# A change to a kernel

A Trainium2 kernel in Tile. Each change is traced through the code before it is run; then its result is given, and at the end why.

## The inputs

From the reference program:

~~~python
kernel_name = 'mk_conv_preact_d4_conv_nchw128_3cdb8c'
~~~

The reference program's inputs, by name, type and shape:

~~~text
x: float32 [2, 128, 56, 56]
L0_conv_w_qkv: float32 [384, 128]
L0_conv_w_proj: float32 [128, 128]
L0_conv_b_proj: float32 [128]
L0_conv_ln_g: float32 [128]
L0_conv_ln_b: float32 [128]
L1_conv_weight: float32 [128, 128, 3, 3]
L1_conv_bias: float32 [128]
L2_conv_router_w: float32 [512, 8]
L2_conv_w1: float32 [8, 512, 2048]
L2_conv_w2: float32 [8, 1024, 512]
L3_conv_f_in_w: float32 [512, 128]
L3_conv_f_conv_w: float32 [256, 4]
L3_conv_f_conv_b: float32 [256]
L3_conv_f_xproj_w: float32 [40, 256]
L3_conv_f_dt_w: float32 [256, 8]
L3_conv_f_dt_b: float32 [256]
L3_conv_f_Alog: float32 [256, 16]
L3_conv_f_D: float32 [256]
L3_conv_f_out_w: float32 [128, 256]
L3_conv_b_in_w: float32 [512, 128]
L3_conv_b_conv_w: float32 [256, 4]
L3_conv_b_conv_b: float32 [256]
L3_conv_b_xproj_w: float32 [40, 256]
L3_conv_b_dt_w: float32 [256, 8]
L3_conv_b_dt_b: float32 [256]
L3_conv_b_Alog: float32 [256, 16]
L3_conv_b_D: float32 [256]
L3_conv_b_out_w: float32 [128, 256]
L3_conv_fuse_w: float32 [128, 256]
L3_conv_ln_w: float32 [128]
L3_conv_ln_b: float32 [128]
~~~

## The kernel

This version passes the check below. Parts that the changes do not touch are left out, as marked.

~~~python
from contextlib import ExitStack
import concourse.bass as bass
import concourse.tile as tile
from concourse import mybir
from concourse.masks import make_identity
from concourse._compat import with_exitstack
F32 = mybir.dt.float32
AF = mybir.ActivationFunctionType
ALU = mybir.AluOpType
AX = mybir.AxisListType
PSUM = bass.MemoryType.PSUM
EXP_LN = "natural_log_exp_and_others"
# ... lines 13 to 19 left out
T = 112
NT = BLK // T
class Net:
    def __init__(self, ctx, tc, a):
        self.tc, self.nc, self.a = tc, tc.nc, a
        nc = self.nc
        self.const = ctx.enter_context(tc.tile_pool(name="const", bufs=1))
        self.small = ctx.enter_context(tc.tile_pool(name="small", bufs=3))
# ... lines 28 to 45 left out
        self.eps = self.const.tile([P, 1], F32, name="eps")
        nc.gpsimd.memset(self.eps, 1e-5)
        self.ones = self.const.tile([1, T], F32, name="ones")
        nc.gpsimd.memset(self.ones, 1.0)
    def inverse_root(self, out, v):
        nc = self.nc
        n, m = out.shape
        ve = self.small.tile([P, NT], F32, name="ir_v", tag="ir_v")[:n, :m]
        t = self.small.tile([P, NT], F32, name="ir_t", tag="ir_t")[:n, :m]
        nc.vector.tensor_scalar_add(ve, v, 1e-5)
        nc.scalar.activation(t, ve, AF.Ln)
        nc.scalar.activation(out, t, AF.Exp, scale=-0.5)
        nc.vector.tensor_mul(t, ve, out)
        nc.vector.scalar_tensor_tensor(t, t, -0.5, out, ALU.mult, ALU.mult)
        nc.vector.scalar_tensor_tensor(out, t, 1.5, out, ALU.add, ALU.mult)
# ... lines 61 to 68 left out
    def take_stats(self, b, k):
        if k == 0:
            self.stats[b] = self.small.tile([P, NBLK, 6], F32, name=f"st{b}", tag=f"st{b}")
        self.nc.vector.bn_stats(self.stats[b][:, k, :], self.xb(b, k))
    def group_norm(self, b, pool, tag):
        nc, small = self.nc, self.small
        mv = small.tile([P, 2], F32, name="gn_mv", tag="gn_mv")
        nc.vector.bn_aggr(mv, self.stats[b].rearrange("p k s -> p (k s)"))
        ps = pool.tile([P, 512], F32, name="gn_ps", tag=tag)
        nc.tensor.matmul(ps[:, 0:1], self.group, mv[:, 0:1], start=True, stop=True)
        mean = small.tile([P, 1], F32, name="gn_mean", tag="gn_mean")
        nc.vector.tensor_copy(mean, ps[:, 0:1])
        d = small.tile([P, 1], F32, name="gn_d", tag="gn_d")
        nc.vector.tensor_sub(d, mv[:, 0:1], mean)
        q = small.tile([P, 1], F32, name="gn_q", tag="gn_q")
        nc.vector.scalar_tensor_tensor(q, d, d, mv[:, 1:2], ALU.mult, ALU.add)
        ps2 = pool.tile([P, 512], F32, name="gn_ps2", tag=tag)
        nc.tensor.matmul(ps2[:, 0:1], self.group, q, start=True, stop=True)
        rstd = small.tile([P, 1], F32, name="gn_rstd", tag="gn_rstd")
        self.inverse_root(rstd, ps2[:, 0:1])
        return mean, rstd
    def normed(self, out, in_, mean_rstd):
        self.nc.vector.tensor_scalar(out, in_, mean_rstd[0], mean_rstd[1], ALU.subtract, ALU.mult)
# ... lines 92 to 96 left out
    def layer_norm_onto(self, y, gain, bias, x, work, pool, tag):
        nc, small = self.nc, self.small
        st = small.tile([T, NT, 6], F32, name="ln_st", tag="ln_st")
        mv = small.tile([T, NT, 2], F32, name="ln_mv", tag="ln_mv")
        for t in range(NT):
            nc.vector.bn_stats(st[:, t, :], y[:, t, :])
            nc.vector.bn_aggr(mv[:, t, :], st[:, t, :])
        rstd = small.tile([T, NT], F32, name="ln_rstd", tag="ln_rstd")
        self.inverse_root(rstd, mv[:, :, 1])
        yn = work.tile([T, NT, P], F32, name="ln_yn", tag="ln_yn")
        for t in range(NT):
            nc.vector.tensor_scalar(
                yn[:, t, :], y[:, t, :], mv[:, t, 0:1], rstd[:, t : t + 1], ALU.subtract, ALU.mult
            )
        ps = pool.tile([P, 512], F32, name="ln_ps", tag=tag)
        for t in range(NT):
            nc.tensor.transpose(ps[:, t * T : (t + 1) * T], yn[:, t, :], self.ident[:T, :T])
        z = work.tile([P, BLK], F32, name="ln_z", tag="ln_z")
        nc.scalar.activation(z, ps[:, :BLK], AF.Identity, bias=bias, scale=gain)
        nc.gpsimd.tensor_add(x, x, z)
def agent_attention(net, wide=None, conv=None):
    tc, nc, a = net.tc, net.nc, net.a
    heads, hd, agents, side = 4, 32, 49, 7
    scale = hd**-0.5
    tiles = [(m, min(P, N - m)) for m in range(0, N, P)]
    with ExitStack() as ctx:
# ... lines 123 to 158 left out
        def queries(b):
            xn = image[b]
            sums = net.small.tile([P, side, side], F32, name="ag_sum", tag="ag_sum")
            nc.vector.tensor_reduce(
                sums, xn.rearrange("p (a r s q) -> p a s r q", a=side, r=8, s=side), AX.XY, ALU.add
# ... lines 164 to 186 left out
            for k in range(NBLK):
                et = work.tile([2 * agents, 2, BLK], F32, name="et", tag="et", bufs=1)
                e_ps = sc_ps.tile([P, 2, 512], F32, name="e_ps", tag="sc")
                for half in range(2):
# ... lines 191 to 198 left out
                    mx = net.small.tile([T, 2 * heads], F32, name="a_mx", tag="a_mx")
# ... lines 200 to 202 left out
                    nc.scalar.activation(e, e, AF.Exp, scale=scale)
                    sm = net.small.tile([T, 2 * heads], F32, name="a_sm", tag="a_sm")
                    nc.vector.tensor_reduce(sm, e, AX.X, ALU.add)
                    nc.vector.reciprocal(sm, sm)
                    en = work.tile(shape, F32, name="a_en", tag="a_en")
                    nc.gpsimd.tensor_tensor(en, e, sm.unsqueeze(2).to_broadcast(shape), ALU.mult)
# ... lines 209 to 218 left out
                for p in range(2):
# ... lines 220 to 223 left out
                    nc.scalar.mul(qs[b, p][:, k * BLK : (k + 1) * BLK], q_ps[:, :BLK], scale)
# ... lines 225 to 253 left out
        def maxima(b, p, k):
            q = qs[b, p]
            nmx = net.small.tile([T, NT, 2], F32, name="nmx", tag="nmx")
            for t in range(NT):
                t0 = k * BLK + t * T
                part = net.small.tile([T, 2, NBLK], F32, name="mx_part", tag="mx_part")
                for m in range(NBLK):
                    sc = sc_ps.tile([P, 2, 512], F32, name="sc_a", tag="sc")
                    for j in range(2):
                        nc.tensor.matmul(
                            sc[:T, j, :BLK],
                            q[:, t0 : t0 + T],
                            ks[b, 2 * p + j][:, m * BLK : (m + 1) * BLK],
                            start=True,
                            stop=True,
                        )
                    nc.vector.tensor_reduce(part[:, :, m], sc[:T, :, :BLK], AX.X, ALU.max)
                nc.vector.tensor_reduce(nmx[:, t, :], part, AX.X, ALU.max, negate=True)
            row = ps.tile([P, 512], F32, name="row_ps", tag="mm")
            for j in range(2):
                r = slice(64 * j + hd, 64 * j + hd + 1)
                for t in range(NT):
                    nc.tensor.matmul(
                        row[r, t * T : (t + 1) * T], nmx[:, t, j : j + 1], net.ident[:T, :T], start=True, stop=True
                    )
                nc.vector.tensor_copy(q[r, k * BLK : (k + 1) * BLK], row[r, :BLK])
        def attend(b, p, k):
            q = qs[b, p]
            cols = slice(k * BLK, (k + 1) * BLK)
            if p == 0 and k == 0:
                atts[b] = work.tile([P, N], F32, name=f"att{b}", tag="att", bufs=1)
            av = ps.tile([P, 512], F32, name="av", tag="av")
            for i, (m, size) in enumerate(tiles):
                sc = sc_ps.tile([P, 2, 512], F32, name="sc_b", tag="sc")
                for j in range(2):
                    nc.tensor.matmul(
                        sc[:size, j, :BLK], ks[b, 2 * p + j][:, m : m + size], q[:, cols], start=True, stop=True
                    )
                ex = work.tile([P, 2, BLK], F32, name="ex", tag="ex", bufs=2)
                nc.scalar.activation(ex[:size], sc[:size, :, :BLK], AF.Exp)
                for j in range(2):
                    nc.tensor.matmul(
                        av[64 * j : 64 * j + 64, :BLK],
                        va[:size, i, 2 * p + j, :],
                        ex[:size, j, :],
                        start=i == 0,
                        stop=i == len(tiles) - 1,
                    )
            for j in range(2):
                h = 2 * p + j
                rec = work.tile([P, BLK], F32, name="rec", tag="rec")
                r = slice(h * hd, (h + 1) * hd)
                nc.vector.reciprocal(rec[r, :], av[64 * j + hd : 64 * j + 2 * hd, :BLK])
                nc.vector.tensor_tensor(atts[b][r, cols], av[64 * j : 64 * j + hd, :BLK], rec[r, :], ALU.mult)
        def project(b, k):
            y = ps.tile([P, 512], F32, name="y_ps", tag="mm")
            y3 = y[:T, :].rearrange("t (n c) -> t n c", c=P)
            for t in range(NT):
                t0 = k * BLK + t * T
                nc.tensor.matmul(y3[:, t, :], net.ones, bp, start=True, stop=False)
                nc.tensor.matmul(y3[:, t, :], atts[b][:, t0 : t0 + T], wpt, start=False, stop=True)
            net.layer_norm_onto(y3, ln_g, ln_b, net.xb(b, k), work, ps, "mm")
            net.take_stats(b, k)
        blocks = [(b, p, k) for b in range(NB) for p in range(2) for k in range(NBLK)]
        for i in range(len(blocks) + 1):
            if i < len(blocks):
                b, p, k = blocks[i]
                if p == 0 and k == 0:
                    normalized(b)
                    queries(b)
                if k == 0:
                    keys(b, p)
                maxima(b, p, k)
            if i > 0:
                b, p, k = blocks[i - 1]
                if p == 0 and k == 0:
                    values(b)
                attend(b, p, k)
                if p == 1:
                    project(b, k)
    return []
def short_attention(net, wide, conv):
    tc, nc, a = net.tc, net.nc, net.a
    heads, hd, agents, side = 4, 32, 49, 7
    scale = hd**-0.5
# ... lines 339 to 345 stand in the diff
        ps = ctx.enter_context(tc.tile_pool(name="l0_ps", bufs=3, space=PSUM))
        def bank(name):
            t = ps.tile([P, 2, 512], F32, name=name, tag="sc")
            return t[:, 0, :]
        class Banks:
            def tile(self, shape, dtype, name, tag):
                return bank(name)
        banks = Banks()
        w = one.tile([P, 3, P], F32, name="w_qkv")
        nc.gpsimd.dma_start(w, a["L0_conv_w_qkv"].rearrange("(s o) c -> o s c", o=P))
        wp = one.tile([P, P], F32, name="w_proj")
        nc.gpsimd.dma_start(wp, a["L0_conv_w_proj"])
        bp = one.tile([T, P], F32, name="b_proj")
        nc.gpsimd.dma_start(bp, a["L0_conv_b_proj"].rearrange("(o c) -> o c", o=1).to_broadcast([T, P]))
        ln_g, ln_b = net.column("L0_conv_ln_g"), net.column("L0_conv_ln_b")
        wk = one.tile([P, P], F32, name="wk")
        net.transposed(wk, w[:, 1, :], banks, "mm")
        wv = one.tile([P, P], F32, name="wv")
        net.transposed(wv, w[:, 2, :], banks, "mm")
        wpt = one.tile([P, P], F32, name="wpt")
        net.transposed(wpt, wp, banks, "mm")
        full = one.tile([P, P], F32, name="full")
        nc.gpsimd.memset(full, 1.0)
        ends = one.tile([P, 2, NB, NBLK], F32, name="ends")
        asum = one.tile([T, NB, NBLK, 4 * heads], F32, name="asum")
        taps = conv.loads(one.tile([P, N], F32, name="cw", tag="k1")[:, : 9 * P], bank)
        class Image:
            pass
        images = []
        for b in range(NB):
            m = Image()
            m.b = b
            m.xn = one.tile([P, PAD * PAD], F32, name=f"xn{b}", tag=f"xn{b}")[:, :N]
            m.va = one.tile([P, len(tiles), P], F32, name=f"va{b}")
            m.sums = one.tile([P, side, side], F32, name=f"ag_sum{b}")
            m.agbd = one.tile([P, heads, agents], F32, name=f"agbd{b}")
            nc.gpsimd.memset(m.agbd, 0.0)
            m.agt = one.tile([2 * agents, 2, P], F32, name=f"agt{b}")
            m.g = one.tile([P, na], F32, name=f"g{b}")
            images.append(m)
        def stats(m, k):
            net.take_stats(m.b, k)
        def norm(m):
            m.norm = net.group_norm(m.b, banks, "mm")
        def spread(m, k):
            cols = slice(k * BLK, (k + 1) * BLK)
            if m is images[0] and k % 2 == 0:
                if k == 0:
                    m.shift = net.small.tile([P, 1], F32, name="xn_shift", tag="xn_shift")
                    nc.vector.scalar_tensor_tensor(m.shift, m.norm[0], -1.0, m.norm[1], ALU.mult, ALU.mult)
                nc.scalar.activation(m.xn[:, cols], net.xb(m.b, k), AF.Identity, bias=m.shift, scale=m.norm[1])
            else:
                net.normed(m.xn[:, cols], net.xb(m.b, k), m.norm)
            nc.vector.tensor_reduce(
                m.sums[:, k, :], m.xn[:, cols].rearrange("p (r s q) -> p s r q", r=8, s=side), AX.XY, ALU.add
            )
        def agents_of(m):
            flat = m.agbd.rearrange("p h a -> p (h a)")
            for h in range(heads):
                rows = slice(h * hd, (h + 1) * hd)
                nc.vector.tensor_scalar_mul(
                    m.agbd[rows, h, :], m.sums.rearrange("p a s -> p (a s)")[rows, :], 1.0 / 64.0
                )
        def agent_products(m):
            g_ps = ps.tile([P, 2, 512], F32, name="g_ps", tag="sc")
            flat = m.agbd.rearrange("p h a -> p (h a)")
            nc.tensor.matmul(g_ps[:, 0, :na], w[:, 0, :], flat, start=True, stop=True)
            for p in range(2):
                pair = m.agbd[:, 2 * p : 2 * p + 2, :].rearrange("p h a -> p (h a)")
                nc.tensor.transpose(g_ps[: 2 * agents, 1, p * P : (p + 1) * P], pair, net.ident)
            def fetch():
                nc.scalar.copy(m.g, g_ps[:, 0, :na])
                nc.scalar.copy(m.agt.rearrange("c p d -> c (p d)"), g_ps[: 2 * agents, 1, : 2 * P])
            return fetch
        def keys(m, k):
            if k == 0:
                m.k = one.tile([P, N], F32, name=f"k{m.b}", tag=f"k{m.b}")
            cols = slice(k * BLK, (k + 1) * BLK)
            k_ps = bank("k_ps")
            nc.tensor.matmul(k_ps[:, :BLK], wk, m.xn[:, cols], start=True, stop=True)
# ... lines 426 to 438 left out
        class Block:
            def __init__(self, m, k):
                self.m, self.k = m, k
            def q_scores(self):
                m = self.m
                s_ps = ps.tile([P, 2, 512], F32, name="s_ps", tag="sc")
                for i in range(NT):
# ... lines 446 to 452 left out
                return lambda: nc.scalar.activation(e2, s_ps[:T, :, : 2 * na], AF.Exp, scale=scale)
            def q_softmax(self):
                sm = asum[:, self.m.b, self.k, :]
                nc.vector.tensor_reduce(sm, self.e, AX.X, ALU.add)
                inv = net.small.tile([T, 4 * heads], F32, name="a_inv", tag="a_inv")
                nc.vector.reciprocal(inv, sm)
                nc.gpsimd.tensor_tensor(
                    self.e, self.e, inv.unsqueeze(2).to_broadcast([T, 4 * heads, agents]), ALU.mult
                )
            def q_turn(self):
                e_ps = ps.tile([P, 2, 512], F32, name="e_ps", tag="sc")
                for i in range(NT):
# ... lines 465 to 472 left out
                return lambda: nc.scalar.copy(self.et, e_ps[: 2 * agents, :, :BLK])
            def q_mix(self):
                q_ps = bank("q_ps")
                for p in range(2):
                    nc.tensor.matmul(q_ps[:, :BLK], self.m.agt[:, p, :], self.et[:, p, :], start=p == 0, stop=p == 1)
                self.q = work.tile([P, BLK], F32, name="q", tag="q")
                return lambda: nc.scalar.copy(self.q, q_ps[:, :BLK])
            def score(self, i):
                at, size = tiles[i]
                if i == 0:
                    self.ex, self.total, self.far = {}, None, None
                ex = work.tile([P, heads, BLK], F32, name="ex", tag="ex", bufs=5)
                self.ex[i] = ex
                for g in range(2):
                    sc = ps.tile([P, 2, 512], F32, name="sc", tag="sc")
                    for j in range(2):
                        rows = slice((2 * g + j) * hd, (2 * g + j + 1) * hd)
                        nc.tensor.matmul(
                            sc[:size, j, :BLK], self.m.k[rows, at : at + size], self.q[rows, :], start=True, stop=True
                        )
                    nc.scalar.activation(ex[:size, 2 * g : 2 * g + 2, :], sc[:size, :, :BLK], AF.Exp, scale=scale)
                if i in FAR:
                    if i == FAR[1]:
                        self.far = work.tile([P, heads, BLK], F32, name="ex_far", tag="ex_far", bufs=1)
                        nc.gpsimd.tensor_add(self.far, self.ex[FAR[0]], ex)
                    elif i != FAR[0]:
                        nc.gpsimd.tensor_add(self.far, self.far, ex)
                else:
                    near = [n for n in range(i) if n not in FAR]
                    if len(near) == 1:
                        self.total = work.tile([P, heads, BLK], F32, name="ex_sum", tag="ex_sum")
                        nc.vector.tensor_add(self.total, self.ex[near[0]], ex)
                    elif near:
                        nc.vector.tensor_add(self.total[:size], self.total[:size], ex[:size])
                if i == JOIN:
                    nc.vector.tensor_add(self.total, self.total, self.far)
            def average(self, i):
                at, size = tiles[i]
                if i == 0:
                    self.av = ps.tile([P, 512], F32, name="av", tag="av", bufs=1)
                for h in range(heads):
                    rows = slice(h * hd, (h + 1) * hd)
                    nc.tensor.matmul(
                        self.av[rows, :BLK],
                        self.m.va[:size, i, rows],
                        self.ex[i][:size, h, :],
                        start=i == 0,
                        stop=i == STEPS - 1,
                    )
                if i == STEPS - 1:
                    def fetch():
                        self.att = work.tile([P, BLK], F32, name="att", tag="att")
                        nc.scalar.copy(self.att, self.av[:, :BLK])
                    return fetch
            def sum_up(self):
                self.den = ps.tile([P, 512], F32, name="den", tag="den", bufs=1)
                for h in range(heads):
                    rows = slice(h * hd, (h + 1) * hd)
                    nc.tensor.matmul(
                        self.den[rows, :BLK], full[:, rows], self.total[:, h, :], start=True, stop=True
                    )
            def divide(self):
                rec = work.tile([P, BLK], F32, name="rec", tag="rec", bufs=1)
                nc.vector.reciprocal(rec, self.den[:, :BLK])
                nc.vector.tensor_mul(self.att, self.att, rec)
                nc.vector.tensor_reduce(ends[:, 0, self.m.b, self.k : self.k + 1], rec, AX.X, ALU.max)
                nc.vector.tensor_reduce(ends[:, 1, self.m.b, self.k : self.k + 1], rec, AX.X, ALU.min)
            def project(self):
                y_ps = bank("y_ps")
                for t in range(NT):
                    nc.tensor.matmul(
                        y_ps[:T, t * P : (t + 1) * P], self.att[:, t * T : (t + 1) * T], wpt, start=True, stop=True
                    )
                self.y = work.tile([T, NT, P], F32, name="y", tag="y")
                return lambda: nc.scalar.copy(self.y.rearrange("t n c -> t (n c)"), y_ps[:T, :])
            def measure(self):
                nc.vector.tensor_tensor(self.y, self.y, bp.unsqueeze(1).to_broadcast([T, NT, P]), ALU.add)
                st = net.small.tile([T, NT, 6], F32, name="ln_st", tag="ln_st")
                self.mv = net.small.tile([T, NT, 2], F32, name="ln_mv", tag="ln_mv")
                for t in range(NT):
# ... lines 553 to 561 stand in the diff
                        self.y[:, t, :],
                        self.mv[:, t, 0:1],
                        rstd[:, t : t + 1],
                        ALU.subtract,
                        ALU.mult,
                    )
            def turn_back(self):
                z_ps = bank("z_ps")
                for t in range(NT):
                    nc.tensor.transpose(z_ps[:, t * T : (t + 1) * T], self.y[:, t, :], net.ident[:T, :T])
                def fetch():
                    z = work.tile([P, BLK], F32, name="z", tag="z", bufs=1)
                    nc.scalar.activation(z, z_ps[:, :BLK], AF.Identity, bias=ln_b, scale=ln_g)
                    x = net.xb(self.m.b, self.k)
                    nc.gpsimd.tensor_add(x, x, z)
                return fetch
            def restat(self):
                net.take_stats(self.m.b, self.k)
        def do(stage):
            fetch = stage()
            if fetch:
                fetch()
        blocks = [Block(m, k) for m in images for k in range(NBLK)]
        def opening(m):
            todo = [lambda k=k: stats(m, k) for k in range(NBLK)]
            todo.append(lambda: norm(m))
            for k in range(NBLK):
                todo += [lambda k=k: spread(m, k), lambda k=k: keys(m, k)]
            todo += [lambda: agents_of(m), lambda: agent_products(m)]
            if m is images[0]:
                first = [getattr(blocks[0], ahead[i]) for i in sorted(ahead)]
                v = values_of(m)
                todo += [v[0], first[0], v[1], v[2], first[1], v[3], first[2], v[4], first[3]]
            else:
                todo += values_of(m)
            return todo
# ... lines 598 to 606 stand in the diff
        }
        ahead = {9: "q_scores", 11: "q_softmax", 15: "q_turn", 18: "q_mix"}
        rest = values_of(images[0])[5:] + taps + opening(images[1])
        E = mybir.EngineType
        with tc.manual_schedule(engines={E.PE, E.Activation, E.DVE}):
            nc.scalar.preload_act_table_set(EXP_LN)
            late = None
            for stage in opening(images[0]):
                fetch = stage()
                if late:
                    late()
                late = fetch
            late()
            fetches, waiting = [], []
            prev = None
            for n, blk in enumerate(blocks):
                if n == len(blocks) - 2:
                    pad = one.tile([P, PAD * PAD], F32, name="pad0", tag="xn0")
                    rest = [lambda: conv.norm(0, banks, "mm")]
                    rest += [lambda k=k: conv.pad(0, pad, k) for k in range(NBLK)]
                for i in range(STEPS):
                    for f in fetches:
                        f()
                    fetches = []
                    blk.score(i)
                    waiting.append((blk, i))
                    quota = 0 if i == 1 else 2 if i == 3 else 1
                    if n == 0 and i == 0:
                        quota = 0
                    for _ in range(quota):
                        if len(waiting) > 1:
                            who, at = waiting.pop(0)
                            fetches.append(who.average(at))
                    if i == 2 and prev:
                        prev.sum_up()
                    stage = None
                    if i in after and prev:
                        stage = getattr(prev, after[i])
                    elif i in ahead and n + 1 < len(blocks):
                        stage = getattr(blocks[n + 1], ahead[i])
                    elif rest and (i > 2 or n == 0):
                        stage = rest.pop(0)
                    if stage:
                        fetches.append(stage())
                    fetches = [f for f in fetches if f]
                prev = blk
            assert not rest
            while waiting:
                who, at = waiting.pop(0)
                fetches.append(who.average(at))
            prev.sum_up()
            for f in fetches:
# ... lines 659 to 665 stand in the diff
                conv.block(0, k, pad, bank("conv_ps"))
                if k < len(tail) and tail[k] and fetch:
                    fetch()
            bad = net.small.tile([P, 4], F32, name="bad", tag="bad")
            nc.vector.memset(bad, 0.0)
            worst = net.small.tile([P, 4], F32, name="worst", tag="worst")
            aflat = asum.rearrange("t b k h -> t (b k h)")
            for n, (v, op, cmp, limit) in enumerate(
                (
                    (ends[:, 0].rearrange("p b k -> p (b k)"), ALU.max, ALU.is_gt, 1e20),
                    (ends[:, 1].rearrange("p b k -> p (b k)"), ALU.min, ALU.is_lt, 1e-30),
                    (aflat, ALU.max, ALU.is_gt, 1e30),
                    (aflat, ALU.min, ALU.is_lt, 1e-20),
                )
            ):
                size = v.shape[0]
                nc.vector.tensor_reduce(worst[:size, n : n + 1], v, AX.X, op)
                nc.vector.tensor_single_scalar(bad[:size, n : n + 1], worst[:size, n : n + 1], limit, cmp)
            total = net.small.tile([P, 1], F32, name="bad_sum", tag="bad_sum")
            nc.vector.tensor_reduce(total, bad, AX.X, ALU.add)
            w_ps = bank("w_ps")
            nc.tensor.matmul(w_ps[0:1, 0:1], full[:, 0:1], total, start=True, stop=True)
            nc.vector.tensor_single_scalar(wide, w_ps[0:1, 0:1], 0.5, ALU.is_gt)
    return [0]
PAD = HW + 2
class Conv3x3:
    def __init__(self, net, keep):
        self.net = net
        self.wt = keep.tile([P, 9, P], F32, name="cwt")
        self.bias = net.column("L1_conv_bias")
        self.norms = {}
    def loads(self, raw, bank):
        net, nc = self.net, self.net.nc
        w = raw.rearrange("f (c k) -> f c k", k=9)
        nc.gpsimd.dma_start(w, net.a["L1_conv_weight"].rearrange("f c i j -> f c (i j)"))
        def turn(some):
            ps = bank("cw_ps")
            for n, k in enumerate(some):
                nc.tensor.transpose(ps[:, n * P : (n + 1) * P], w[:, :, k], net.ident)
            to = self.wt[:, some[0] : some[-1] + 1, :].rearrange("c k f -> c (k f)")
            return lambda: nc.scalar.copy(to, ps[:, : len(some) * P])
        return [lambda some=some: turn(some) for some in (range(0, 4), range(4, 8), range(8, 9))]
    def norm(self, b, ps, tag):
        self.norms[b] = self.net.group_norm(b, ps, tag)
    def pad(self, b, pad, k):
        nc = self.net.nc
        p3 = pad.rearrange("c (h w) -> c h w", w=PAD)
        r0 = 1 + k * ROWS
        edges = [p3[:, r0 : r0 + ROWS, 0], p3[:, r0 : r0 + ROWS, PAD - 1]]
        if k == 0:
            edges.append(p3[:, 0, :])
        if k == NBLK - 1:
            edges.append(p3[:, PAD - 1, :])
        for edge in edges:
            nc.gpsimd.memset(edge, 0.0)
        self.net.normed(
            p3[:, r0 : r0 + ROWS, 1 : PAD - 1],
            self.net.xb(b, k).rearrange("c (h w) -> c h w", w=HW),
            self.norms[b],
        )
    def block(self, b, k, pad, acc):
        net, nc = self.net, self.net.nc
        p3 = pad.rearrange("c (h w) -> c h w", w=PAD)
        for n in range(9):
            i, j = divmod(n, 3)
            nc.tensor.matmul(
                acc[:, :BLK].rearrange("f (r w) -> f r w", w=HW),
                self.wt[:, n, :],
                p3[:, k * ROWS + i : k * ROWS + i + ROWS, j : j + HW],
                start=n == 0,
                stop=n == 8,
            )
        nc.vector.scalar_tensor_tensor(net.xb(b, k), acc[:, :BLK], self.bias, net.xb(b, k), ALU.add, ALU.add)
        net.take_stats(b, k)
SLOTS = 128
TILES = 32
class PatchExperts:
    def __init__(self, net, keep):
        self.net, self.keep = net, keep
        self.experts, self.hidden = 8, 1024
# ... lines 746 to 752 left out
    def route(self, dram, wpool, conv):
        net, nc, a = self.net, self.net.nc, self.net.a
# ... lines 755 to 760 left out
        with tc.tile_pool(name="l2_route", bufs=1) as one, tc.tile_pool(
            name="l2_route_ps", bufs=2, space=PSUM
        ) as ps:
# ... lines 764 to 772 left out
            nc.vector.tensor_reduce(four, net.ident.rearrange("p (q e) -> p e q", q=4), AX.X, ALU.add)
# ... lines 774 to 778 left out
            before = one.tile([T, T], F32, name="before")
# ... lines 780 to 799 left out
            nc.gpsimd.tensor_scalar(floor, count_to[:, :most], float(SLOTS), 0.0, ALU.mult, ALU.add)
# ... lines 801 to 805 left out
            def patches(b):
# ... lines 807 to 842 left out
                for n in range(2):
# ... lines 844 to 846 left out
                    nc.vector.tensor_tensor(hot, hot, rank.unsqueeze(1).to_broadcast(here), ALU.mult)
                    nc.vector.tensor_reduce(lead[:, some], hot, AX.X, ALU.max)
                    nc.vector.tensor_tensor(hot, hot, wide(lead), ALU.is_equal)
                    if n == 0:
                        nc.vector.scalar_tensor_tensor(
# ... lines 852 to 855 left out
                            ALU.mult,
                            ALU.add,
# ... lines 858 to 873 left out
            nc.scalar.activation(share[1], share[1], AF.Exp)
# ... lines 875 to 887 left out
            nc.vector.tensor_tensor_scan(
# ... lines 889 to 892 left out
                ALU.mult,
                ALU.add,
# ... lines 895 to 903 left out
            nc.vector.tensor_reduce(tiles, over, AX.X, ALU.add)
            ends = one.tile([P, experts], F32, name="ends")
            nc.vector.tensor_tensor_scan(ends, every_e(net, one, experts), tiles, 0.0, ALU.mult, ALU.add)
# ... lines 907 to 917 left out
            nc.vector.tensor_reduce(whose, past, AX.X, ALU.add)
# ... lines 919 to 925 left out
            nc.vector.tensor_tensor(
# ... lines 927 to 929 left out
                ALU.add,
            )
            nc.vector.tensor_tensor(slot, slot, start[:T].unsqueeze(1).to_broadcast(shape), ALU.add)
# ... lines 933 to 938 left out
            for n, room in enumerate(rooms):
                is_slot = room[:T, : nt * SLOTS].rearrange("t (n s) -> t n s", s=SLOTS)
                what = room[:T, nt * SLOTS : nt * (SLOTS + 2 * TILES)].rearrange("t (n h j) -> t n h j", h=2, j=TILES)
                nc.vector.tensor_tensor(hots[n], hots[n], slot, ALU.mult)
                at = one.tile([T, nt], F32, name=f"at{n}")
                nc.vector.tensor_reduce(at, hots[n], AX.X, ALU.add)
# ... lines 945 to 952 left out
                nc.vector.scalar_tensor_tensor(low, tile_f, -float(SLOTS), at, ALU.mult, ALU.add)
# ... lines 954 to 960 left out
                nc.vector.tensor_tensor(
                    what[:, :, 1, :], what[:, :, 0, :], share[n].unsqueeze(2).to_broadcast(by_tile), ALU.mult
                )
                nc.vector.tensor_tensor(
                    what[:, :, 0, :], what[:, :, 0, :], token.unsqueeze(2).to_broadcast(by_tile), ALU.mult
# ... lines 966 to 996 left out
        net, nc, a = self.net, self.net.nc, self.net.a
# ... lines 998 to 1064 left out
        before = last
# ... lines 1066 to 1075 left out
    def combine(self, b, gathered, bank):
        net, nc = self.net, self.net.nc
        half = self.half
        for k in range(self.nt // NB):
# ... lines 1080 to 1092 left out
            for q in range(4):
                xv = self.place(b, q)[:, r0 : r0 + T // half, :]
                nc.vector.tensor_tensor(
                    xv, xv, tp[:, q * T : (q + 1) * T].rearrange("c (h w) -> c h w", w=half), ALU.add
# ... lines 1097 to 1104 left out
class MambaWeights:
    def __init__(self, net, one, nat, bank):
# ... lines 1107 to 1112 left out
            def tile(self, shape, dtype, name, tag):
                return bank(name)
# ... lines 1115 to 1120 left out
        for n, d in enumerate("fb"):
# ... lines 1122 to 1160 left out
            nc.scalar.activation(w.A, w.A, AF.Exp)
            nc.vector.tensor_scalar(w.A, w.A, 1e-28, -1.0, ALU.max, ALU.mult)
# ... lines 1163 to 1183 left out
def mamba_pair(net, out, wts, combine):
# ... lines 1185 to 1199 left out
    with ExitStack() as ctx:
# ... lines 1201 to 1214 left out
        def arrive(b):
            combine(b, gathered, wide_bank)
            mean, rstd = net.group_norm(b, ps, "mm")
            both_of = work.tile([P, 2], F32, name=f"norm{b}", tag=f"norm{b}", bufs=1)
            nc.vector.scalar_tensor_tensor(both_of[:, 0:1], mean, -1.0, rstd, ALU.mult, ALU.mult)
            nc.vector.tensor_copy(both_of[:, 1:2], rstd)
# ... lines 1221 to 1224 left out
        class Block:
# ... lines 1226 to 1228 left out
            def norm(self):
                self.xn = pads[(self.b * NBLK + self.k) % 2]
                scale, shift = norms[self.b]
                nc.scalar.activation(
# ... lines 1233 to 1235 left out
                    bias=shift,
                    scale=scale,
# ... lines 1238 to 1256 left out
            def measure(self):
                st = net.small.tile([T, NT, 6], F32, name="ln_st", tag="ln_st")
                self.mv = net.small.tile([T, NT, 2], F32, name="ln_mv", tag="ln_mv")
                for t in range(NT):
                    nc.vector.bn_stats(st[:, t, :], self.y[:, t, :])
                for t in range(NT):
                    nc.vector.bn_aggr(self.mv[:, t, :], st[:, t, :])
            def root(self):
                t = net.small.tile([T, NT], F32, name="ln_t", tag="ln_t")
                self.rstd = net.small.tile([T, NT], F32, name="ln_rstd", tag="ln_rstd")
                nc.scalar.activation(t, self.mv[:, :, 1], AF.Ln, bias=net.eps[:T])
                nc.scalar.activation(self.rstd, t, AF.Exp, scale=-0.5)
            def newton(self):
                t = net.small.tile([T, NT], F32, name="ln_t", tag="ln_t")
                v = net.small.tile([T, NT], F32, name="ln_v", tag="ln_v")
                self.shift = net.small.tile([T, NT], F32, name="ln_shift", tag="ln_shift")
                nc.gpsimd.tensor_scalar(v, self.mv[:, :, 1], -0.5, -0.5e-5, ALU.mult, ALU.add)
                nc.gpsimd.tensor_mul(t, v, self.rstd)
                nc.gpsimd.tensor_mul(t, t, self.rstd)
                nc.gpsimd.tensor_scalar(t, t, 1.0, 1.5, ALU.mult, ALU.add)
                nc.gpsimd.tensor_mul(self.rstd, self.rstd, t)
                nc.gpsimd.tensor_mul(t, self.mv[:, :, 0], self.rstd)
                nc.gpsimd.tensor_scalar(self.shift, t, -1.0, 0.0, ALU.mult, ALU.add)
            def normalize(self):
                for t in range(NT):
                    nc.scalar.activation(
# ... lines 1283 to 1285 left out
                        bias=self.shift[:, t : t + 1],
                        scale=self.rstd[:, t : t + 1],
                    )
            def turn_back(self):
                z_ps = mm("z_ps")
                for t in range(NT):
                    nc.tensor.transpose(z_ps[:, t * T : (t + 1) * T], self.y[:, t, :], net.ident[:T, :T])
                def fetch():
                    z = self.room[:, :BLK]
                    nc.scalar.activation(z, z_ps[:, :BLK], AF.Identity, bias=ln_b, scale=ln_w)
# ... lines 1296 to 1300 left out
        class Half:
# ... lines 1302 to 1304 left out
            def conv(self, m):
# ... lines 1306 to 1318 left out
                return lambda: nc.scalar.activation(
                    self.xc[:, m, :], pm[:, :BLK], AF.Identity, bias=w.conv_b[:, m : m + 1]
# ... lines 1321 to 1352 left out
            def step(self, m):
# ... lines 1354 to 1358 left out
                bias = self.w.dt_b[:, m : m + 1]
                def fetch():
                    nc.scalar.activation(self.e[:, m, :], pm[:, :BLK], AF.Abs, bias=bias)
                    nc.scalar.activation(self.dt[:, m, :], pm[:, :BLK], AF.Relu, bias=bias)
                return fetch
            def exps(self):
                self.u = work.tile([P, 2, BLK], F32, name="sp_u", tag="sp_u", bufs=1)
                nc.scalar.activation(self.e, self.e, AF.Exp, scale=-1.0)
                nc.scalar.activation(self.u, self.e, AF.Identity, bias=1.0)
            def error(self):
                nc.vector.scalar_tensor_tensor(self.e, self.u, 1.0, self.e, ALU.subtract, ALU.subtract)
            def log(self):
                nc.scalar.activation(self.u, self.u, AF.Ln)
# ... lines 1372 to 1392 left out
            def decay(self, u):
                j, m = self.unit(u)
                self.dA[u] = ps.tile([P, 1024], F32, name="dA", tag="dA", bufs=2)
                for r in range(2):
                    nc.scalar.activation(
                        self.dA[u][:, r * BLK : (r + 1) * BLK],
                        self.dt2[:, m, r, :],
                        AF.Exp,
                        scale=self.w.A[:, j, 2 * m + r : 2 * m + r + 1],
                    )
            def push(self, u):
# ... lines 1404 to 1406 left out
                nc.gpsimd.tensor_tensor(
                    self.dBu[u], self.dtu2[:, m], self.B[:, j, :].unsqueeze(1).to_broadcast(shape), ALU.mult
# ... lines 1409 to 1415 left out
            def scan(self, u):
# ... lines 1417 to 1424 left out
                nc.vector.tensor_tensor_scan(hf, af, bf, 0.0, ALU.mult, ALU.add)
                if m == 1:
                    shape = [P, 4, BLK]
                    h4 = h.rearrange("p m r t -> p (m r) t")
                    if self.by_pool(u):
                        c = self.C[:, self.w.pooled.index(j), :].unsqueeze(1).to_broadcast(shape)
                        nc.gpsimd.tensor_tensor(h4, h4, c, ALU.mult)
                    else:
                        c = self.c_ps[:, :BLK].unsqueeze(1).to_broadcast(shape)
                        nc.vector.tensor_tensor(h4, h4, c, ALU.mult)
# ... lines 1435 to 1462 left out
        for n, blk in enumerate(blocks):
# ... lines 1464 to 1519 left out
            book(at + 8, blk.measure)
            book(at + 9, blk.root)
# ... lines 1522 to 1577 left out
def layers(tc, a, out, wide, attention):
    with ExitStack() as ctx:
        net = Net(ctx, tc, a)
        keep = ctx.enter_context(tc.tile_pool(name="keep2", bufs=1, side="right"))
        with tc.tile_pool(name="l1_keep", bufs=1) as taps:
# ... lines 1583 to 1587 left out
            with tc.tile_pool(name="l2_w", bufs=2) as wpool:
                with tc.tile_pool(name="l1_ps", bufs=2, space=PSUM) as ps, tc.tile_pool(name="l1", bufs=2) as nat:
# ... lines 1590 to 1607 left out
                with tc.tile_pool(name="l2_work", bufs=2, reuse_waits="tile") as work, tc.tile_pool(
# ... lines 1609 to 1639 left out
~~~

## The check

Each version is built for the chip and then run in the instruction-level simulator with its race detector on. The run must end, and the outputs must be finite and agree with the reference within bounds. A version can fail by a data race, a semaphore race, a deadlock, NaN or inf, wrong values, a read of memory that it has not written, or a refusal by the build. The simulator fills memory that was never written with NaN and refuses most reads of bytes that still belong to an earlier tile. Tile gives a tile its slot at its first write; tiles of one tag take their slots in the order in which the code first writes them, while other ready work may be reordered; a deadlock over slots is found when the kernel is built.

## Change 1, to the kernel above

~~~diff
--- before.py
+++ after.py
@@ -339,7 +339,7 @@
     na = heads * agents
     tiles = [(m, min(P, N - m)) for m in range(0, N, P)]
     STEPS = len(tiles)
-    FAR, JOIN = (0, 1, 3, 5, 7, 9, 13, 15), 19
+    FAR, JOIN = (0, 1, 3, 5, 7, 9, 11, 13), 20
     with ExitStack() as ctx:
         one = ctx.enter_context(tc.tile_pool(name="l0_one", bufs=1))
         work = ctx.enter_context(tc.tile_pool(name="l0_work", bufs=2))
@@ -553,9 +553,17 @@
                     nc.vector.bn_stats(st[:, t, :], self.y[:, t, :])
                 for t in range(NT):
                     nc.vector.bn_aggr(self.mv[:, t, :], st[:, t, :])
+            def root(self):
+                t = net.small.tile([T, NT], F32, name="ln_t", tag="ln_t")
+                self.rstd = net.small.tile([T, NT], F32, name="ln_rstd", tag="ln_rstd")
+                nc.scalar.activation(t, self.mv[:, :, 1], AF.Ln, bias=net.eps[:T])
+                nc.scalar.activation(self.rstd, t, AF.Exp, scale=-0.5)
             def normalize(self):
-                rstd = net.small.tile([T, NT], F32, name="ln_rstd", tag="ln_rstd")
-                net.inverse_root(rstd, self.mv[:, :, 1])
+                rstd = self.rstd
+                t = net.small.tile([T, NT], F32, name="ln_t", tag="ln_t")
+                nc.vector.scalar_tensor_tensor(t, self.mv[:, :, 1], 1e-5, rstd, ALU.add, ALU.mult)
+                nc.vector.scalar_tensor_tensor(t, t, -0.5, rstd, ALU.mult, ALU.mult)
+                nc.vector.scalar_tensor_tensor(rstd, t, 1.5, rstd, ALU.add, ALU.mult)
                 for t in range(NT):
                     nc.vector.tensor_scalar(
                         self.y[:, t, :],
@@ -598,9 +606,10 @@
         def values_of(m):
             return [lambda i=i: values(m, i) for i in range(0, len(tiles), 4)]
         after = {
-            4: "divide",
+            3: "divide",
             7: "project",
-            10: "measure",
+            8: "measure",
+            10: "root",
             12: "normalize",
             14: "turn_back",
             17: "restat",
@@ -659,7 +668,6 @@
                 if f:
                     f()
             tail = [getattr(prev, after[i]) for i in sorted(after)]
-            tail[4:4] = [None]
             for k in range(NBLK):
                 if k < len(tail) and tail[k]:
                     fetch = tail[k]()
~~~

### Trace

1. Hunks in order.
 - `FAR, JOIN`: the set summed on GpSimd becomes 0,1,3,5,7,9,11,13, and the join moves from 19 to 20. It touches tags `ex` (5 bufs), `ex_far` (1), `ex_sum` (2).
 - New `root` and a rewritten `normalize`: tags `ln_t` and `ln_rstd` in `net.small` (3 bufs), reads of `self.mv` and `net.eps`.
 - `after`: divide moves 4→3, measure 10→8, root is added at 10. This also changes which steps remain for `rest`.
 - Tail: the inserted `None` is dropped.

2. Sizes. With BLK a block of 448 columns, NT = 4. NBLK = 7 and N = 3136 fit the 56-wide image and the 7-way `sums` index. The constant lines themselves are left out. Then `tiles` has 25 entries, the last of size 64, so STEPS = 25.

3. Does every exponential enter the denominator exactly once? i=0: in FAR, no add. i=1: `self.far = ex[0] + ex`. i=2: `near` is empty, no add. i=3: far += ex[3]. i=4: `near` = [2], so `total` = ex[2]+ex[4]. i=5,7,9,11,13 go to far, and 6,8,10,12,14 go to total. From 15 on every tile goes to total, including 20. At 20 the join follows that add, when far has all eight terms. At 24 only rows :64 are added, while all 128 rows of `total` were written at step 4. The sum is complete.

4. Can five `ex` slots starve? The write of ex[i] needs a free slot of tag `ex`, which it has at the latest once the tiles up to ex[i-5] are released by their average matmuls and adds. ex[11] is now read by GpSimd at step 11, and ex[16] may need its slot. That add needs only far and ex[11], both written earlier in the code. ex[2] must live until step 4, when tiles 2, 3 and 4 are inside the window of five. `ex_far` has one slot: the next block writes it at its step 1, after the join read at step 20. Every wait points to earlier work; the GpSimd queue, which `manual_schedule` does not list, has no add depending on later work.

5. Does divide at step 3 have both inputs? Queue `waiting`: block 0 after i=0 holds 1, i=1 holds 2, i=2 pops one and leaves 2, i=3 pops two and leaves 1; afterwards each step pops i-1. At i=24 tile 23 is popped and tile 24 stays. In the next block, i=0 has quota 1 and pops the previous tile 24, whose `fetch` is appended to `fetches`. At the start of i=1 it runs: `self.att = work.tile(...)` and the ScalarE copy. At i=2, `prev.sum_up()` writes `den`. At i=3 `divide` reads `den` and `att`, both written in earlier steps of the code.

6. Could step 3 close a cycle on VectorE? `divide` waits for the den matmuls, which wait for `total`, last written at the preceding block's step 24 on VectorE, earlier in its order. The PE before them does average(0), which waits for the `av` slot, freed by the step-1 copy on ScalarE. None waits for anything behind `divide`. `den` has one slot, read by this reciprocal before the next `sum_up`. Earlier release only loosens it.

7. project, measure, root. At step 7 `project` fills `y_ps`; its copy to `self.y` runs at the start of step 8 from `fetches`, before `stage = getattr(prev, after[i])` calls measure in step 8. So the write of `y` precedes the bias add in the code. Measure fills all of `mv` for t = 0..3. Root at step 10 reads `self.mv[:, :, 1]` on ScalarE, two steps later. Tile supplies the semaphore across engines.

8. Operands of root. `net.eps[:T]` is [112,1] F32, written by `nc.gpsimd.memset(self.eps, 1e-5)` in `Net.__init__`. It is a per-partition bias, which the Trainium skill's ScalarE page allows as a [128,1] pointer operand. Input and output are both [112,4]. Ln and Exp are in `EXP_LN`, the set preloaded. That page gives both functions to that set, so no swap to another set is needed.

9. Newton step. r = exp(-0.5 ln(v+1e-5)). Then t = (v+1e-5)·r, t = -0.5·t·r, r = (t+1.5)·r, which is r(1.5 − 0.5(v+eps)r²). This is the same function as `inverse_root`. The in-place writes have identical addresses for input and output. They are VectorE instructions on SBUF starting at partition 0, so no input quadrants differ.

10. Small slots. `ln_t` gets two tiles per block (root, normalize) over three slots; each is read only within its own stage. `ln_rstd` gets one, live from step 10 to 12. The rest stages in between use `gn_*` and `ir_*` tags. `mv` lives from 8 to 12, one tile per block. The same tags and shapes are already in `mamba_pair` on `net.small`, so the pool does not grow.

11. Lost `rest` steps. Block 0 has no prev: 25 − 4 ahead = 21 steps. Later blocks: steps 3..24 are 22, less 7 and 4, giving 11 (was 12). `rest` holds 2 values + 3 taps + 31 opening stages = 36. 21 + 11 leave 4, finished in block 2; `blocks[7]` first needs image 1 during block 6. Values 5 and 6 of image 0 still go in block 0 at steps 0 and 1, ahead of tile 20. At n=12 the list is replaced by 8 stages, which 11 steps consume, so `assert not rest` holds. `conv.norm(0)` moves from step 3 to 4; image 0's last restat was in block 7.

12. PSUM slots. `sc` has three two-bank tiles, 6 banks, plus `av` and `den`: 8. Score takes two, a stage takes one, released by the fetch at the next step's start. Root takes none. In `group_norm` at step 4, the second tile waits only for earlier readers.

13. Tail. Sorted: divide, project, measure, root, normalize, turn_back, restat, seven entries for seven k. Project's fetch runs after conv block 1, before measure at k=2. Root at 3, normalize at 4, transposes at 5 with the fetch adding into `x` after that block, and restat at 6 reads `x` after that add. Without the `None`, no stage is dropped or called before its producer.

14. Weighing. The riskiest new access is `divide` at step 3, closed by the fetch at step 1 and `if i == 2 and prev: prev.sum_up()`. The next is `self.y` in measure at 8, closed by the fetch at the start of that step. No step found a fault; the forecast is that the version passes.

Verdict before the run: it passes the check (chance of passing: 92 in 100).

### Result

The version passed the check.

## Why change 1 passed

A near version read memory that it had not written, or went out of bounds:

~~~text
RuntimeError: Attempt to read data for sbuf tensor st1_4129 (id: 405) accessed memory that's partially uninitialized
~~~

From that version to this one:

~~~diff
--- before.py
+++ after.py
@@ -669,5 +669,4 @@
                     f()
             tail = [getattr(prev, after[i]) for i in sorted(after)]
-            tail[4:4] = [None]
             for k in range(NBLK):
                 if k < len(tail) and tail[k]:
~~~

The place most easily broken is the tail after the last block. `for k in range(NBLK)` calls `tail[k]()` only for k below NBLK, which the trace works out as 7. The old `after` held six stages, so `tail[4:4] = [None]` made exactly seven entries, with `restat` last at index 6. The change adds `root`, so `after` alone holds seven: divide, project, measure, root, normalize, turn_back, restat.

The near version kept the inserted `None`. That made eight entries and put `restat` at index 7, which no k reaches. Its `take_stats` never wrote `self.stats[1][:, 6, :]` of the tile that the last image's first restat had opened. The message names `st1_4129` as "partially uninitialized", which fits: six of seven rows written. The reader is likely the `bn_aggr` of the next `group_norm` for image 1, probably reached through `Conv3x3.norm`; that call for image 1 is not among the printed lines, and the message does not name the reader.

Deleting the line keeps `restat` at index 6. It stays after turn_back at index 5, whose fetch adds into `x` first. The deciding rule comes from the code, the loop bound against the list length; the check supplies the refusal of unwritten bytes.

On a chip. No chip run of this version is shown, and a pass in the simulator leaves that open.

The trace in hindsight. The forecast was right. Step 13 decided it: "seven entries for seven k", with restat at 6 and the fetch of turn_back before it. The near version's message confirms that this count carries the result. Recounts of the denominator set, the `waiting` queue, the 36 rest stages and 21 then 11 free steps agree with the code. One remark in step 10 is false, without effect on the forecast: no `rest` stage falls between root at 10 and normalize at 12. Loop step 11 goes to `q_softmax` from `ahead`, whose small tag is `a_inv`, and in the last block `rest` is already empty. Step 14 ranked `divide` at step 3 as riskiest, while the near version broke in the tail; step 13 had closed that place. Step 2 took BLK, N and NBLK by inference, since their lines are left out; NT follows from BLK by the printed `NT = BLK // T`. The pass settles the early `divide`, the earlier `measure` and the later join for the simulator only.

To carry over. When a stage is added to a list that a fixed-length loop drains by index, recount the entries, placeholders included, against the loop bound, and check that the last stage still runs before the buffer it fills is read.
